# A change to a kernel

A Trainium2 kernel in raw Bass. Each change is traced through the code before it is run; then its result is given, and at the end why.

## The inputs

From the reference program:

~~~python
kernel_name = 'mk_prb_d1_jaxref_r4_09bffb'
_drawn_inputs = setup_inputs
def setup_inputs(seed: int=0):
    np.random.seed(seed)
    _w = jnp.asarray
    def _L0_attn_setup():
        import jax, jax.numpy as jnp
        import numpy as np
        import math
        N_EMBD = 512
        N_HEADS = 16
        HEAD_DIM = N_EMBD // N_HEADS
        CTX = 512
        def alibi_bias(seq_len: int, n_heads: int) -> jnp.ndarray:
            i = jnp.arange(seq_len)[:, None]
            j = jnp.arange(seq_len)[None, :]
            pos = jnp.where(j <= i, (j - i).astype(jnp.float32), 0.0)
            slopes = 2.0 ** (-8.0 / jnp.arange(1, n_heads + 1, dtype=jnp.float32))
            return slopes[:, None, None] * pos[None, :, :]
        def causal_mask(seq_len: int) -> jnp.ndarray:
            i = jnp.arange(seq_len)[:, None]
            j = jnp.arange(seq_len)[None, :]
            return jnp.where(j > i, -jnp.inf, 0.0).astype(jnp.float32)
        key = jax.random.key(seed)
        k_x, k_qkv, k_o = jax.random.split(key, 3)
        scale = 1.0 / math.sqrt(N_EMBD)
        x = jax.random.normal(k_x, (2, CTX, N_EMBD), dtype=jnp.float32)
        W_qkv = jax.random.normal(k_qkv, (N_EMBD, 3 * N_EMBD), dtype=jnp.float32) * scale
        W_o = jax.random.normal(k_o, (N_EMBD, N_EMBD), dtype=jnp.float32) * scale
        return {'x': x, 'W_qkv': W_qkv, 'W_o': W_o}
    _L0_attn_in = _L0_attn_setup()
    def _L0_ffn_setup():
        import jax, jax.numpy as jnp
        import numpy as np
        B, S, H, E = (4, 512, 512, 8)
        key = jax.random.key(seed)
        k_x, k_wg, k_w, k_b = jax.random.split(key, 4)
        x = jax.random.normal(k_x, (B, S, H), dtype=jnp.float32)
        wg = jax.random.normal(k_wg, (H, E), dtype=jnp.float32) * (1.0 / np.sqrt(H))
        W = jax.random.normal(k_w, (E, H, H), dtype=jnp.float32) * (1.0 / np.sqrt(H))
        b = jax.random.normal(k_b, (E, H), dtype=jnp.float32) * 0.01
        return {'x': x, 'wg': wg, 'W': W, 'b': b}
    _L0_ffn_in = _L0_ffn_setup()
    _d = {'L0_attn_x': _L0_attn_in['x'], 'L0_attn_W_qkv': _L0_attn_in['W_qkv'], 'L0_attn_W_o': _L0_attn_in['W_o'], 'L0_ffn_wg': _L0_ffn_in['wg'], 'L0_ffn_W': _L0_ffn_in['W'], 'L0_ffn_b': _L0_ffn_in['b']}
    _x0 = _d['L0_attn_x']
    _d['L0_attn_x'] = jax.random.normal(jax.random.fold_in(jax.random.key(seed), 1), (2, 2048, 512), dtype=_x0.dtype)
    del _x0
    return _d
def setup_inputs(seed=0):
    import zlib
    import numpy as np
    out = dict(_drawn_inputs(seed))
    spreads = {}
    factors = {'L0_ffn_b': 8.0}
    for name, (base, spread) in spreads.items():
        noise = np.random.default_rng([zlib.crc32(name.encode()), seed]).standard_normal(out[name].shape)
        drawn = base * np.exp(spread * noise) if base else spread * noise
        out[name] = jnp.asarray(drawn.astype(out[name].dtype))
    for name, factor in factors.items():
        out[name] = (out[name] * factor).astype(out[name].dtype)
    return out
~~~

## The kernel

This version passes the check below. Parts that the changes do not touch are left out, as marked.

~~~python
from contextlib import ExitStack
import numpy as np
import concourse.bass as bass
from concourse import mybir
from concourse.alu_op_type import AluOpType as ALU
F32 = mybir.dt.float32
F32R = mybir.dt.float32r
BF16 = mybir.dt.bfloat16
I32 = mybir.dt.int32
ACT = mybir.ActivationFunctionType
AX = mybir.AxisListType
P = 128
B, S, D = 2, 2048, 512
H, DH = 16, 32
E = 8
N = B * S
CH = 512
NCH = N // CH
TPC = CH // P
NT = N // P
KC = D // P
HG = P // DH
G = B * H // HG
GB = H // HG
# ... lines 25 to 31 stand in the diff
SCALE = float(np.float32(1.0) / np.sqrt(np.float32(DH)))
SLOPES = [float(np.float32(2.0) ** (np.float32(-8.0) / np.float32(i))) for i in range(1, H + 1)]
ROW_ALIBI = 3 * DH
# ... lines 35 to 83 left out
        last = None
# ... lines 85 to 95 left out
def plan_of(g, last):
    if last:
        return PLAN_LAST, BANKS_LAST
    if isinstance(g, int) and g == 0:
# ... lines 100 to 109 left out
def wait_past(eng, sem, count):
    if not isinstance(count, int) or count > 0:
# ... lines 112 to 116 left out
def prenorm_alibi_attention_plus_top1_experts(nc, x, w_qkv, w_o, w_g, w_e, b_e, out):
# ... lines 118 to 120 left out
    m.q_hi_d = nc.dram_tensor("q_hi_d", [G, P, S], F32).ap()
    m.q_lo_d = nc.dram_tensor("q_lo_d", [G, P, S], F32).ap()
    m.k_hi_d = nc.dram_tensor("k_hi_d", [G, P, S], F32).ap()
    m.k_lo_d = nc.dram_tensor("k_lo_d", [G, P, S], F32).ap()
# ... lines 125 to 131 stand in the diff
    with ExitStack() as held:
        def sb(name, shape, dt):
            return held.enter_context(nc.sbuf_tensor(name, shape, dt))
        m.ident = sb("ident", [P, P], F32)
        m.ident_bf = sb("ident_bf", [P, P], BF16)
# ... lines 137 to 143 stand in the diff
        m.max_shift = sb("max_shift", [P, H * QT], F32)
        project_and_route(nc, m)
        with ExitStack() as c:
            with nc.sbuf_tensor("w_nat", [P, 2, E, KC, D], F32) as m.w_nat:
                pass
            m.q_aug = c.enter_context(nc.sbuf_tensor("q_aug", [P, 2, HG, S], F32R))
            m.k_aug = c.enter_context(nc.sbuf_tensor("k_aug", [P, 2, HG, S], F32R))
            attend(nc, m)
            right = lambda n, s, d: held.enter_context(nc.sbuf_tensor(n, s, d, side="right"))
            m.wo_hi = right("wo_hi", [P, KC, D], F32R)
            m.wo_lo = right("wo_lo", [P, KC, D], F32R)
# ... lines 155 to 157 left out
def project_and_route(nc, m):
    NQK = 2 * D // P
    NG = NQK + TPC
    BANKS = 4
    AHEAD = 6
# ... lines 163 to 169 stand in the diff
        sem = lambda n: c.enter_context(nc.semaphore(n))
        w_f = sb("w_f", [P, KC, 3 * D], F32)
        w_hi = sb("w_hi", [P, KC, 3 * D], F32R)
        w_lo = sb("w_lo", [P, KC, 3 * D], F32R)
# ... lines 174 to 176 left out
        xt = sb("xt", [P, 2, TPC, D], F32)
        xn = sb("xn", [P, 2, TPC, D], F32)
# ... lines 179 to 182 left out
        st_v = sb("st_v", [P, 2, D], F32)
# ... lines 184 to 200 left out
        key_i = sb("key_i", [P, KEYS], I32)
        key_all = sb("key_all", [P, KEYS], F32)
        key_f = sb("key_f", [P, KEYS], F32)
        sk = sb("sk", [P, KEYS], F32)
# ... lines 205 to 211 stand in the diff
        first_f = sb("first_f", [P, QT], F32)
        lg = sb("lg", [P, NT, E], F32)
        lg2 = sb("lg2", [P, NT, E], F32)
        ex = sb("ex", [P, NT, E], F32)
        probs = sb("probs", [P, NT, E], F32)
        cand = sb("cand", [P, NT, E], F32)
        hot = sb("hot", [P, NT, E], F32)
        hot_bf = sb("hot_bf", [P, NT, E], BF16)
        totals = sb("totals", [P, NT, E], F32)
        run = [sb("run0", [P, NT, E], F32), sb("run1", [P, NT, E], F32)]
# ... lines 222 to 227 stand in the diff
        full_f = sb("full_f", [P, NT], F32)
        tile_i = sb("tile_i", [P, SLOT_TILES], I32)
        tile_f = sb("tile_f", [P, SLOT_TILES], F32)
        more_than = sb("more_than", [P, E, NT], F32)
# ... lines 232 to 234 left out
        below = sb("below", [P, SLOT_TILES, E], F32)
        expert = sb("expert", [P, SLOT_TILES], F32)
# ... lines 237 to 241 left out
        log_ps = pb("log_ps", [P, NT, 2 * E], F32)
        rank_ps, total_ps = (trans_ps[:, b, 0:NT * E].rearrange("p (n e) -> p n e", e=E) for b in (0, 1))
# ... lines 244 to 249 left out
        group_done, copied, lo_done = sem("group_done"), sem("copied"), sem("lo_done")
# ... lines 251 to 257 left out
        rows_stored, zeros_stored = sem("rows_stored"), sem("zeros_stored")
# ... lines 259 to 269 left out
        with nc.Block() as block:
            @block.sync
            def _(sp):
# ... lines 273 to 282 left out
                def body(i, half, more):
                    ch = 2 * i + half
                    batch, cc = i // (QC // 2), (i % (QC // 2)) * 2 + half
                    sp.wait_ge(xn_done, (ch + 1) * TPC)
                    sp.dma_start(xn_c[ch], xn[:, half]).then_inc(xn_stored[half], 16)
                    if not isinstance(i, int) or i < NCH // 2 - 1:
                        sp.dma_start(xt[:, half], x_c[ch + 2]).then_inc(x_loaded[half], 16)
                    for e in range(NQK):
                        hi_d, lo_d = (m.q_hi_d, m.q_lo_d) if e < NQK // 2 else (m.k_hi_d, m.k_lo_d)
                        g = batch * GB + e % GB
                        sp.wait_ge(copied, ch * NG + e + 1)
                        sp.dma_start(hi_d[g, :, bass.ts(cc, CH)], st_hi[:, e % BANKS].bitcast(F32)).then_inc(hi_stored[e % BANKS], 16)
                        sp.wait_ge(lo_done, ch * NQK + e + 1)
                        sp.dma_start(lo_d[g, :, bass.ts(cc, CH)], st_lo[:, e % BANKS].bitcast(F32)).then_inc(lo_stored[e % BANKS], 16)
                    for a in range(TPC):
                        sp.wait_ge(copied, ch * NG + NQK + a + 1)
                        sp.dma_start(v_c[ch * TPC + a], st_v[:, a % 2]).then_inc(v_stored[a % 2], 16)
# ... lines 300 to 307 left out
            def _(pool):
# ... lines 309 to 311 left out
                for t in (m.ident, m.ident_bf):
                    nc.gpsimd.affine_select(out=t[:], in_=t[:], compare_op=ALU.not_equal, fill=1.0, base=0,
                                            pattern=[[-1, P]], channel_multiplier=1).then_inc(ident_done, 1)
# ... lines 315 to 319 left out
                for h in range(H):
                    here = slice(h * EIGHTS, (h + 1) * EIGHTS)
                    nc.gpsimd.memset(cols_row[0:1, 0, here], SLOPES[h]).then_inc(cols_set, 1)
                    nc.gpsimd.memset(cols_row[0:1, 1, here], float(h * S)).then_inc(cols_set, 1)
# ... lines 324 to 327 left out
                nc.gpsimd.memset(zero_f[:], 0.0).then_inc(filled, 1)
                nc.gpsimd.memset(tri[:], 1.0).then_inc(made, 1)
                nc.gpsimd.memset(ones_bf[:], 1.0).then_inc(made, 1)
                nc.gpsimd.iota(rank_i[:], [[-1, E]], base=E, channel_multiplier=0).then_inc(made, 1)
                nc.gpsimd.iota(full_i[:], [[P, NT]], base=0, channel_multiplier=0).then_inc(made, 1)
                nc.gpsimd.iota(tile_i[:], [[1, SLOT_TILES]], base=0, channel_multiplier=0).then_inc(made, 1)
                pool.wait_ge(made, 5)
                nc.gpsimd.affine_select(out=tri[:], in_=tri[:], compare_op=ALU.is_gt, fill=0.0, base=0,
                                        pattern=[[1, P]], channel_multiplier=-1).then_inc(made, 1)
                nc.gpsimd.iota(key_i[:], [[1, KEYS]], base=0, channel_multiplier=KEYS).then_inc(tables, 1)
                nc.gpsimd.iota(rel_i[:], [[P, QT]], base=-P * (QT - TPC), channel_multiplier=1).then_inc(tables, 1)
                nc.gpsimd.iota(first_i[:], [[CH, QC], [0, TPC]], base=0, channel_multiplier=0).then_inc(tables, 1)
# ... lines 340 to 347 left out
                nc.gpsimd.tensor_scalar(sk[:], key_f[:], slope_col[:, 0:1], None, ALU.mult).then_inc(tables, 1)
# ... lines 349 to 354 left out
                for h in range(H):
                    nc.gpsimd.tensor_scalar(m.alibi_bias[:, bass.ts(h, QT)], rel_f[:], SLOPES[h], None, ALU.mult)
                    nc.gpsimd.tensor_scalar(shift[:, h // HG, h % HG], first_f[:].rearrange("p (c i) -> p c i", c=QC),
                                            SLOPES[h], None, ALU.mult)
                pool.wait_ge(group_done, 1)
# ... lines 360 to 363 left out
                for r in (0, 1):
                    pool.dma_start(q_row[r], one_f[0:HG * EIGHTS]).then_inc(rows_stored, 16)
                for r in (2, 3, 4, 5):
# ... lines 367 to 380 stand in the diff
                def norm(ch, i, half):
                    for a in range(TPC):
                        if isinstance(ch, int) and ch == 0 and a < TPC - 1:
                            dve.wait_ge(x_first[a], 16)
                        elif a == TPC - 1 or not (isinstance(ch, int) and ch == 0):
# ... lines 386 to 389 left out
                    nc.vector.tensor_tensor(mean2[:], stats[:, :, 1], stats[:, :, 4], ALU.add).then_inc(var_done, 1)
                    nc.vector.tensor_tensor(diff[:], stats[:, :, 1], stats[:, :, 4], ALU.subtract).then_inc(var_done, 1)
                    nc.vector.tensor_tensor(spread[:], stats[:, :, 2], stats[:, :, 5], ALU.add).then_inc(var_done, 1)
                    dve.wait_ge(var_done, v + 3)
                    nc.vector.tensor_scalar(mean[:], mean2[:], 0.5, None, ALU.mult).then_inc(var_done, 1)
                    nc.vector.tensor_tensor(diff_sq[:], diff[:], diff[:], ALU.mult).then_inc(var_done, 1)
                    dve.wait_ge(var_done, v + 5)
                    nc.vector.tensor_scalar(between[:], diff_sq[:], 0.25, EPS, ALU.mult, ALU.add).then_inc(var_done, 1)
                    dve.wait_ge(var_done, v + 6)
                    nc.vector.scalar_tensor_tensor(var_eps[:], spread[:], 1.0 / D, between[:], ALU.mult,
                                                   ALU.add).then_inc(var_done, 1)
# ... lines 401 to 403 left out
                    nc.vector.tensor_tensor(inv_sq[:], inv[:], inv[:], ALU.mult).then_inc(var_done, 1)
                    dve.wait_ge(var_done, v + 9)
                    nc.vector.tensor_tensor(near_one[:], inv_sq[:], var_eps[:], ALU.mult).then_inc(var_done, 1)
                    dve.wait_ge(var_done, v + 10)
                    nc.vector.tensor_scalar(factor[:], near_one[:], -0.5, 1.5, ALU.mult, ALU.add).then_inc(var_done, 1)
                    dve.wait_ge(var_done, v + 11)
                    nc.vector.tensor_tensor(rstd[:], inv[:], factor[:], ALU.mult).then_inc(var_done, 1)
# ... lines 411 to 413 left out
                    for a in range(TPC):
                        nc.vector.tensor_scalar(xn[:, half, a], xt[:, half, a], mean[:, a:a + 1], rstd[:, a:a + 1],
                                                ALU.subtract, ALU.mult).then_inc(xn_done, 1)
# ... lines 417 to 422 left out
                def step(ins):
                    steps[0] += 1
                    ins.then_inc(step_done, 1)
                    dve.wait_ge(step_done, steps[0])
# ... lines 427 to 429 left out
                def shift_logits():
# ... lines 431 to 437 left out
                    v.tensor_tensor(lg[:], lg[:], by_tile(col[:]), ALU.subtract).then_inc(shifted, 1)
# ... lines 439 to 444 left out
                def first_of_largest():
                    step(v.tensor_tensor(cand[:], probs[:], by_tile(m.gate[:]), ALU.is_equal))
                    step(v.tensor_tensor(cand[:], cand[:], rank_f[:].unsqueeze(1).to_broadcast([P, NT, E]), ALU.mult))
                    step(v.tensor_reduce(col[:], cand[:], AX.X, ALU.max))
                    step(v.tensor_tensor(hot[:], cand[:], by_tile(col[:]), ALU.is_equal))
                    v.tensor_copy(hot_bf[:], hot[:]).then_inc(hot_ready, 1)
                def slots():
# ... lines 452 to 455 left out
                    while d < NT:
                        step(v.tensor_copy(run[b][:, 0:d], run[a][:, 0:d]))
                        step(v.tensor_tensor(run[b][:, d:NT], run[a][:, d:NT], run[a][:, 0:NT - d], ALU.add))
                        a, b, d = b, a, 2 * d
                    counts = run[a][:, NT - 1]
                    step(v.tensor_tensor(more_than[:], counts.unsqueeze(2).to_broadcast([P, E, NT]),
                                         full_f[:].unsqueeze(1).to_broadcast([P, E, NT]), ALU.is_gt))
                    step(v.tensor_reduce(tiles[0][:], more_than[:], AX.X, ALU.add))
                    step(v.tensor_copy(start[:], tiles[0][:]))
                    ta, tb, d = 0, 1, 1
                    while d < E:
                        step(v.tensor_copy(tiles[tb][:, 0:d], tiles[ta][:, 0:d]))
                        step(v.tensor_tensor(tiles[tb][:, d:E], tiles[ta][:, d:E], tiles[ta][:, 0:E - d], ALU.add))
                        ta, tb, d = tb, ta, 2 * d
                    step(v.tensor_tensor(start[:], tiles[ta][:], start[:], ALU.subtract))
                    step(v.tensor_scalar(start_row[:], start[:], float(P), None, ALU.mult))
                    step(v.tensor_tensor(place[:], run[a][:], totals[:], ALU.subtract))
                    step(v.tensor_tensor(place[:], rank_ps, place[:], ALU.add))
# ... lines 474 to 480 stand in the diff
                    step(v.tensor_reduce(expert[:], below[:], AX.X, ALU.add))
                    step(v.tensor_scalar(expert[:], expert[:], -1.0, None, ALU.add))
                    step(v.tensor_copy(m.tile_expert[0:1, 0:SLOT_TILES], expert[0:1, :]))
# ... lines 484 to 490 left out
                def body(i, half, more):
                    ch = 2 * i + half
                    if more:
                        norm(ch + 1, i + half, 1 - half)
                    for e in range(NQK):
                        if e == AHEAD and more:
                            low_parts(ch + 1, 1 - half)
                        if not more:
                            route_before(e)
                        dve.wait_ge(copied, ch * NG + e + 1)
                        wait_past(dve, lo_stored[e % BANKS], 16 * (ch * (NQK // BANKS) + e // BANKS))
                        nc.vector.scalar_tensor_tensor(st_lo[:, e % BANKS], group_ps[:, e % BANKS],
                                                       SCALE if e < NQK // 2 else 1.0, st_hi[:, e % BANKS].bitcast(F32),
                                                       ALU.mult, ALU.subtract).then_inc(lo_done, 1)
# ... lines 505 to 519 left out
            def _(act):
# ... lines 521 to 527 left out
                def body(i, half, more):
                    ch = 2 * i + half
                    if more:
                        root_of(ch + 1)
                    act.wait_ge(router_done, ch + 1)
                    nc.scalar.activation(logT[:, bass.ts(ch, CH)], router_ps[0:2 * E, :], ACT.Copy).then_inc(
                        router_copied, 1)
                    for e in range(NQK):
                        if e == AHEAD and more:
                            high_parts(ch + 1, 1 - half)
                        if not more and e == 3:
                            act.wait_ge(shifted, 1)
                            nc.scalar.activation(ex[:], lg[:], ACT.Exp).then_inc(exp_done, 1)
                        act.wait_ge(group_done, ch * NG + e + 1)
                        wait_past(act, hi_stored[e % BANKS], 16 * (ch * (NQK // BANKS) + e // BANKS))
                        nc.scalar.activation(st_hi[:, e % BANKS], group_ps[:, e % BANKS], ACT.Copy,
                                             scale=SCALE if e < NQK // 2 else 1.0).then_inc(copied, 1)
                    for a in range(TPC):
                        act.wait_ge(group_done, ch * NG + NQK + a + 1)
                        wait_past(act, v_stored[a % 2], 16 * (ch * (TPC // 2) + a // 2))
                        nc.scalar.activation(st_v[:, a % 2], group_ps[:, (NQK + a) % BANKS], ACT.Copy).then_inc(copied, 1)
# ... lines 549 to 555 left out
            def _(pe):
# ... lines 557 to 564 left out
                def body(i, half, more):
# ... lines 566 to 573 left out
                    for n in range(NG):
# ... lines 575 to 585 left out
                        if n == 0:
                            wait_past(pe, copied, ch * NG)
# ... lines 588 to 598 left out
                        last.then_inc(group_done, 1)
# ... lines 600 to 604 left out
def attend(nc, m):
    with ExitStack() as c:
        sb = lambda n, s, d: c.enter_context(nc.sbuf_tensor(n, s, d))
        pb = lambda n, s, d: c.enter_context(nc.psum_tensor(n, s, d))
        sem = lambda n: c.enter_context(nc.semaphore(n))
        q_aug, k_aug = m.q_aug, m.k_aug
        v_sb = sb("v_sb", [P, 2, QT, P], F32)
        probs = sb("probs_sb", [P, P_SLOTS, HG, CH], F32)
        pair_sum = sb("pair_sum", [P, 2, HG, CH], F32)
# ... lines 614 to 625 left out
        aug_loaded = [sem("aug_loaded0"), sem("aug_loaded1")]
        first_loaded = [sem(f"first_loaded{cc}") for cc in range(QC - 1)]
        v_loaded = [sem("v_loaded0"), sem("v_loaded1")]
        max_rows_loaded = [sem("max_rows_loaded0"), sem("max_rows_loaded1")]
        y_stored = [sem("y_stored0"), sem("y_stored1")]
        max_scored, max_taken = sem("max_scored"), sem("max_taken")
        max_blank, folded, neg_done, max_turned, max_hi_done, max_lo_done = (
            sem("max_blank"), sem("folded"), sem("neg_done"), sem("max_turned"), sem("max_hi_done"), sem("max_lo_done"))
        bias_ready, scored, exp_done, pv_done, pair_added, pair_used = (
# ... lines 635 to 642 stand in the diff
            step(0, 0, True, False)
            step(1, 1, False, False)
            with eng.Fori(1, G // 2 - 1) as i:
# ... lines 646 to 649 left out
        def base(eng, g, per_group):
            if isinstance(g, int):
                return g * per_group
            r = eng.alloc_register(f"base{nc.next_id()}")
            eng.reg_mov(r, g * per_group)
            return eng.snap(r, min_val=2 * per_group, max_val=G * per_group)
        with nc.Block() as block:
            @block.sync
            def _(sp):
                def load_qk(g, half, here, loaded):
                    gb = g % GB
                    for part, (kk, qq) in enumerate(((m.k_hi_d, m.q_hi_d), (m.k_lo_d, m.q_hi_d), (m.k_hi_d, m.q_lo_d))):
                        rows = slice(part * DH, (part + 1) * DH)
                        for aug, d in ((k_aug, kk), (q_aug, qq)):
                            sp.dma_start(aug[rows, half, :, here].bitcast(F32),
                                         d[g].rearrange("(h d) n -> d h n", d=DH)[:, :, here]).then_inc(loaded, 16)
                    sp.dma_start(k_aug[ROW_ALIBI:ROWS, half, :, here].bitcast(F32),
                                 m.k_rows_d.rearrange("r (g h) n -> g r h n", h=HG)[gb][:, :, here]).then_inc(loaded, 16)
# ... lines 668 to 675 stand in the diff
                    else:
                        load_qk(g, half, slice(0, S), aug_loaded[half])
                    gb = g % GB
                    v_bg = m.v_d.rearrange("(b j p) (g e) -> b g p j e", b=B, p=P, e=P)
                    sp.dma_start(v_sb[:, half], v_bg[g // GB, gb]).then_inc(v_loaded[half], 16)
                    if isinstance(g, int) and g == 0:
                        load_qk(g, half, slice(S - CH, S), aug_loaded[half])
                def max_rows(g, cc, half):
                    n, here = g * QC + cc, slice(cc * CH, (cc + 1) * CH)
                    sp.wait_ge(max_lo_done, n + 1)
                    sp.dma_start(q_aug[ROW_ALIBI:ROW_MAX, half, :, here].bitcast(F32), m.q_rows_d[4:6, :, here]).then_inc(
                        max_rows_loaded[cc % 2], 16)
                    for row, part in ((ROW_MAX, max_hi), (ROW_MAX + 1, max_lo)):
                        for hh in range(HG):
                            sp.dma_start(q_aug[row:row + 1, half, hh, here].bitcast(F32),
                                         part[hh * TPC:(hh + 1) * TPC, cc % 2].bitcast(F32)).then_inc(max_rows_loaded[cc % 2], 16)
                def y_out(g, cc):
                    sp.wait_ge(y_done, g * QC + cc + 1)
                    sp.dma_start(m.y_d[g, :, cc * CH:(cc + 1) * CH], y_sb[:, cc % 2]).then_inc(y_stored[cc % 2], 16)
                def step(g, half, first, last):
                    if first:
# ... lines 697 to 731 left out
                for s in y_stored:
                    sp.wait_ge(s, 16 * G * QC // 2)
                sp.wait_ge(experts_loaded, 16 * E)
            @block.gpsimd
            def _(pool):
                def bias_of(g, half):
# ... lines 738 to 761 stand in the diff
                    nc.gpsimd.tensor_tensor(y_sb[:, cc % 2], y_sb[:, cc % 2], den_sb[:, cc % 2], ALU.mult).then_inc(y_done, 1)
                def step(g, half, first, last):
                    if not last:
                        bias_of(g + 1, 1 - half)
                    exps, used = base(pool, g, NSU), base(pool, g, NPAIR)
                    for p in range(NPAIR + 1):
                        if p in Y_BEFORE_PAIR:
                            back, cc = Y_BEFORE_PAIR[p]
                            if not (first and back):
# ... lines 771 to 779 stand in the diff
                            pool.wait_ge(pair_used, used + (p - 1))
                        for hh in range(HG):
                            pool.wait_ge(exp_done, exps + (r1 * HG + hh + 1))
                            nc.gpsimd.tensor_tensor(pair_sum[:, p % 2, hh], probs[:, s0, hh], probs[:, s1, hh],
                                                    ALU.add).then_inc(pair_added, 1)
# ... lines 785 to 787 left out
            def _(dve):
# ... lines 789 to 797 left out
                def fold(g, cc, units):
# ... lines 799 to 804 left out
                    nc.vector.tensor_tensor(neg_max[:, 0:HG * TPC], m.max_shift[:, bass.ts(n % (GB * QC), HG * TPC)], row_max[:],
# ... lines 806 to 822 left out
                def step(g, half, first, last):
                    events, banks = plan_of(g, last)
                    units = base(dve, g, NMU), None if last else base(dve, g + 1, NMU)
                    for r in range(NR):
                        maxima(events[r], banks, g, units)
                        if r in INVERT_AT:
                            back, cc, k = INVERT_AT[r]
                            if not (first and back):
                                invert(g - back, cc, k)
# ... lines 832 to 836 left out
            def _(act):
                def maxima(events, banks, g):
                    for dg, kind, n in events:
                        if kind == SPLIT:
                            act.wait_ge(max_turned, (g + dg) * QC + n + 1)
                            wait_past(act, max_rows_loaded[n % 2], MAX_ROWS * ((g + dg) * (QC // 2) + n // 2))
                            nc.scalar.activation(max_hi[:, n % 2], max_ps[0:HG * TPC, banks[dg, TURN, n][0], 0:P],
                                                 ACT.Copy).then_inc(max_hi_done, 1)
                def leave(g, cc):
                    act.wait_ge(pv_done, g * NR + LAST_ROUND[cc] + 1)
                    wait_past(act, y_stored[cc % 2], 16 * (g * (QC // 2) + cc // 2))
                    nc.scalar.activation(acc_sb[:, cc % 2], acc_ps[:], ACT.Copy).then_inc(accs_left, 1)
                def step(g, half, first, last):
                    events, banks = plan_of(g, last)
                    act.wait_ge(bias_ready, g + 1)
                    units, rounds, adds = base(act, g, NSU), base(act, g, NR), base(act, g, NPAIR * HG)
                    for r, (cc, jb) in enumerate(ROUNDS):
                        maxima(events[r], banks, g)
                        off = max(0, jb - TPC * cc) * P
                        back, e = earlier_user(r, P_SLOTS, NR)
                        if not (first and back):
                            act.wait_ge(pv_done, rounds + (e + 1 - back * NR))
                            if e in PAIR_OF:
                                act.wait_ge(pair_added, adds + ((PAIR_OF[e] + 1 - back * NPAIR) * HG))
                        dist = jb - TPC * cc + QT - TPC
                        for hh in range(HG):
                            act.wait_ge(scored, units + (r * HG + hh + 1))
                            nc.scalar.activation(probs[:, r % P_SLOTS, hh, off:CH],
                                                 score_ps[:, (r * HG + hh) % S_BANKS, off:CH], ACT.Exp,
                                                 bias=bias[:, half, hh * QT + dist:hh * QT + dist + 1]).then_inc(exp_done, 1)
                        if r in LEAVE_AT:
                            back, done = LEAVE_AT[r]
                            if not (first and back):
                                leave(g - back, done)
# ... lines 871 to 874 left out
            def _(pe):
# ... lines 876 to 891 left out
                def maxima(events, banks, g, half, taken):
                    for dg, kind, n in events:
                        if (dg, kind, n) == (1, UNIT, 0):
                            pe.wait_ge(aug_loaded[1 - half], AUG * ((g + 1) // 2 + 1))
                        if isinstance(g, int) and g == 0 and (dg, kind, n) == (0, UNIT, OF_CHUNK[1][0]):
                            pe.wait_ge(first_loaded[1], AUG)
                        if isinstance(g, int) and g == 0 and (dg, kind, n) == (0, UNIT, OF_CHUNK[QC - 1][0]):
                            pe.wait_ge(aug_loaded[0], AUG)
# ... lines 900 to 953 left out
                def step(g, half, first, last):
                    if first:
                        pe.wait_ge(first_loaded[2], AUG)
                    pe.wait_ge(v_loaded[half], 16 * (g // 2 + 1))
                    exps, adds = base(pe, g, NSU), base(pe, g, NPAIR * HG)
                    taken = base(pe, g, NMU), None if last else base(pe, g + 1, NMU)
                    plan, banks = plan_of(g, last)
                    for r0 in range(0, NR + 2, 2):
                        for r in (r0, r0 + 1) if r0 < NR else ():
                            events = [e for e in plan[r] if e[1] in (UNIT, TURN)]
                            if ROUNDS[r][1] == 0:
                                cc = ROUNDS[r][0]
                                pe.wait_ge(max_rows_loaded[cc % 2], MAX_ROWS * (g * (QC // 2) + cc // 2 + 1))
                            for hh in range(HG):
                                score_unit(half, r, hh, first, exps)
                                maxima(events[len(events) * hh // HG:len(events) * (hh + 1) // HG], banks, g, half, taken)
                        for r in (r0 - 2, r0 - 1) if r0 else ():
                            if has_row_sums(r):
                                row_sums(g, r, exps, adds)
                            value_products(g, half, r, exps)
                pe.wait_ge(first_loaded[0], AUG)
# ... lines 975 to 977 left out
def run_experts(nc, m):
    with ExitStack() as c:
        sb = lambda n, s, d: c.enter_context(nc.sbuf_tensor(n, s, d))
        pb = lambda n, s, d: c.enter_context(nc.psum_tensor(n, s, d))
        sem = lambda n: c.enter_context(nc.semaphore(n))
        wT_hi, wT_lo = (t[:].rearrange("p a h n -> p (a h n)").rearrange("p (e k d) -> p e k d", e=E, k=KC)
                        for t in (m.q_aug, m.k_aug))
        w_nat = [m.w_nat[:, 1, e] for e in range(E // 2)] + [m.w_nat[:, 0, e] for e in range(E // 2)]
        w_order = [*range(E // 2, E), *range(E // 2)]
        bias_all = sb("bias_all", [P, E, D], F32)
        rows = sb("rows", [P, 2, D], F32)
        rT_hi = sb("rT_hi", [P, 2, KC, P], F32R)
        rT_lo = sb("rT_lo", [P, 2, KC, P], F32R)
# ... lines 991 to 997 stand in the diff
        prod_done, y_done = sem("prod_done"), sem("y_rows_done")
        y_stored = [sem("y_rows_stored0"), sem("y_rows_stored1")]
        wo_loaded, wo_hi_done, wo_lo_done, y_loaded = (
            sem("wo_loaded"), sem("wo_hi_done"), sem("wo_lo_done"), sem("y_loaded"))
        NW = E * KC
        WO_AT = 1
        def is_tile(j, n):
            return isinstance(j, int) and j == n
        def tile_pairs(eng, body):
            body(0, 0, 0, True)
            body(1, 0, 1, True)
            with eng.Fori(1, SLOT_TILES // 2) as i:
                body(2 * i, i, 0, True)
# ... lines 1011 to 1043 stand in the diff
                    act.wait_ge(turned, u + 1)
                    nc.scalar.activation(wT_hi[:, w_order[u // KC], u % KC], turn_ps[:, u % 8], ACT.Copy).then_inc(hi_done, 1)
                def high_part(j, half):
                    act.wait_ge(r_turned, j + 1)
# ... lines 1048 to 1050 left out
                def body(j, i, half, more):
                    if more:
                        high_part(j + 1, 1 - half)
                    if is_tile(j, WO_AT):
                        act.wait_ge(wo_loaded, 16)
                        nc.scalar.activation(m.wo_hi[:], m.yT[:, 0], ACT.Copy).then_inc(wo_hi_done, 1)
                high_part(0, 0)
                tile_pairs(act, body)
            @block.vector
            def _(dve):
# ... lines 1061 to 1071 left out
                def body(j, i, half, more):
                    if more:
                        low_part(j + 1, 1 - half)
                    e = dve.value_load(m.tile_expert[0:1, bass.ds(j, 1)], min_val=0, max_val=E - 1)
                    dve.wait_ge(prod_done, j + 1)
                    wait_past(dve, y_stored[half], 16 * i)
                    nc.vector.tensor_tensor(y_rows[:, half], prod_ps[:, half], bias_all[:, e], ALU.add).then_inc(y_done, 1)
                    if is_tile(j, WO_AT):
                        dve.wait_ge(wo_hi_done, 1)
                        nc.vector.tensor_tensor(m.wo_lo[:], m.yT[:, 0], m.wo_hi[:].bitcast(F32),
                                                ALU.subtract).then_inc(wo_lo_done, 1)
                low_part(0, 0)
                dve.wait_ge(b_loaded, 16)
                tile_pairs(dve, body)
            @block.tensor
            def _(pe):
# ... lines 1088 to 1096 left out
                def turn_rows(j, i, half):
                    pe.wait_ge(rows_loaded[half], 16 * (i + 1))
# ... lines 1099 to 1102 left out
                    last.then_inc(r_turned, 1)
                def body(j, i, half, more):
                    if more:
                        turn_rows(j + 1, i + half, 1 - half)
                    e = pe.value_load(m.tile_expert[0:1, bass.ds(j, 1)], min_val=0, max_val=E - 1)
                    pe.wait_ge(r_lo_done, j + 1)
                    wait_past(pe, y_done, j - 1)
                    for k in range(KC):
                        for p, (r_part, w_part) in enumerate(((rT_hi, wT_hi), (rT_lo, wT_hi), (rT_hi, wT_lo))):
                            last = nc.tensor.matmul(prod_ps[:, half], r_part[:, half, k], w_part[:, e, k],
                                                    start=(k == 0 and p == 0), stop=(k == KC - 1 and p == 2))
                    last.then_inc(prod_done, 1)
# ... lines 1115 to 1118 left out
def combine(nc, m):
    BUFS = 4
    with ExitStack() as c:
        sb = lambda n, s, d: c.enter_context(nc.sbuf_tensor(n, s, d))
        pb = lambda n, s, d: c.enter_context(nc.psum_tensor(n, s, d))
        sem = lambda n: c.enter_context(nc.semaphore(n))
# ... lines 1125 to 1137 left out
        with nc.Block() as block:
# ... lines 1139 to 1161 left out
            def _(pool):
                for ch in range(NCH):
                    wait_past(pool, out_done, (ch - BUFS + 1) * TPC)
# ... lines 1165 to 1171 stand in the diff
                for ch in range(NCH):
                    if ch >= Y_BUFS:
                        act.wait_ge(yT_loaded[ch % Y_BUFS], 16 * (ch // Y_BUFS))
# ... lines 1175 to 1177 left out
            def _(dve):
# ... lines 1179 to 1184 left out
                for ch in range(NCH):
                    dve.wait_ge(x_loaded[ch % BUFS], 16 * (ch // BUFS + 1))
                    for a in range(TPC):
# ... lines 1188 to 1192 left out
                        nc.vector.tensor_tensor(r_sb[:, a], attn_ps[:, n % (2 * TPC)], x_sb[:, ch % BUFS, a], ALU.add).then_inc(added, 1)
                        dve.wait_ge(added, n + 1)
                        nc.vector.scalar_tensor_tensor(o_sb[:, ch % 2, a], e_sb[:, ch % BUFS, a],
                                                       m.gate[:, bass.ds(n, 1)], r_sb[:, a],
                                                       ALU.mult, ALU.add).then_inc(out_done, 1)
# ... lines 1198 to 1225 left out
~~~

## The check

Each version is built for the chip and then run in the instruction-level simulator with its race detector on. The run must end, and the outputs must be finite and agree with the reference within bounds. A version can fail by a data race, a semaphore race, a deadlock, NaN or inf, wrong values, a read of memory that it has not written, or a refusal by the build. The simulator fills memory that was never written with NaN and refuses most reads of bytes that still belong to an earlier tile. The race detector takes semaphore waits and drains, with what follows from them, as order. Queue order serves between TensorE's matmuls and transposes, except in the row-tile case below; on another engine it does not order a compute instruction's write after an earlier compute instruction's read, whatever the distance. It also counts as data races, when nothing orders them, two engines on one PSUM bank and 32-partition quadrant, reads included; two matmuls from different row tiles of one tiling mode into one bank and quadrant; and two Pool instructions in which different Q7 cores both read or both write the same 16 partitions, the cores being counted from each operand's start partition. A wait on an engine's compute instruction covers its earlier compute instructions. Most reads of SBUF or PSUM bytes last written under another tensor's name are refused, padding included.

## Change 1, to the kernel above

~~~diff
--- before.py
+++ after.py
@@ -25,7 +25,6 @@
 QT = S // P
 QC = S // CH
 SLOT_TILES = NT + E - 1
-SLOTS = (SLOT_TILES + 1) * P
 Y_BUFS = 2
 EPS = 1e-5
 NEG = -1e30
@@ -125,7 +124,7 @@
     m.v_d = nc.dram_tensor("v_d", [N, D], F32).ap()
     m.xn_d = nc.dram_tensor("xn_d", [N, D], F32).ap()
     m.y_d = nc.dram_tensor("y_d", [G, P, S], F32).ap()
-    m.slot_x_d = nc.dram_tensor("slot_x_d", [SLOTS, D], F32).ap()
+    m.slot_token_d = nc.dram_tensor("slot_token_d", [SLOT_TILES * P, 1], I32).ap()
     m.slot_y_d = nc.dram_tensor("slot_y_d", [SLOT_TILES * P, D], F32).ap()
     m.k_rows_d = nc.dram_tensor("k_rows_d", [4, H, S], F32).ap()
     m.q_rows_d = nc.dram_tensor("q_rows_d", [6, HG, S], F32).ap()
@@ -137,7 +136,7 @@
         m.mask_qk = sb("mask_qk", [P, P], BF16)
         m.mask_kq = sb("mask_kq", [P, P], BF16)
         m.ones = sb("ones", [P, DH], F32)
-        m.slot = sb("slot", [P, NT], I32)
+        m.slot_cell = sb("slot_cell", [P, NT], I32)
         m.gate = sb("gate", [P, NT], F32)
         m.tile_expert = sb("tile_expert", [1, SLOT_TILES + 1], I32)
         m.alibi_bias = sb("alibi_bias", [P, H * QT], F32)
@@ -163,7 +162,6 @@
     NV = 12
     EIGHTS = P // H
     KEYS = S // EIGHTS
-    ZEROED = 2
     with ExitStack() as c:
         sb = lambda n, s, d: c.enter_context(nc.sbuf_tensor(n, s, d))
         pb = lambda n, s, d: c.enter_context(nc.psum_tensor(n, s, d))
@@ -205,7 +203,7 @@
         sk_hi = sb("sk_hi", [P, KEYS], F32R)
         sk_lo = sb("sk_lo", [P, KEYS], F32R)
         one_f = sb("one_f", [P, KEYS], F32)
-        zero_f = sb("zero_f", [P, ZEROED * D], F32)
+        zero_f = sb("zero_f", [P, CH], F32)
         rel_i = sb("rel_i", [P, QT], I32)
         rel_f = sb("rel_f", [P, QT], F32)
         first_i = sb("first_i", [P, QT], I32)
@@ -222,6 +220,9 @@
         place = sb("place", [P, NT, E], F32)
         col = sb("col", [P, NT], F32)
         rcp = sb("rcp", [P, NT], F32)
+        slot = sb("slot_of_token", [P, NT], I32)
+        slot_row = sb("slot_row", [P, NT], I32)
+        slot_tile = sb("slot_tile", [P, NT], I32)
         rank_i = sb("rank_i", [P, E], I32)
         rank_f = sb("rank_f", [P, E], F32)
         full_i = sb("full_i", [P, NT], I32)
@@ -367,14 +368,9 @@
                     pool.dma_start(q_row[r], zero_f[0:HG * EIGHTS, 0:KEYS]).then_inc(rows_stored, 16)
                 pool.dma_start(k_row[0], sk_hi[:].bitcast(F32)).then_inc(rows_stored, 16)
                 pool.dma_start(k_row[1], sk_lo[:].bitcast(F32)).then_inc(rows_stored, 16)
-                slots = m.slot_x_d.rearrange("(n p) d -> p n d", p=P)
-                for n in range(0, SLOTS // P, ZEROED):
-                    if n // ZEROED % 4 == 0:
-                        pool.wait_ge(group_done, NG * (1 + n // (4 * ZEROED)))
-                    k = min(ZEROED, SLOTS // P - n)
-                    pool.dma_start(slots[:, n:n + k, :], zero_f[:, 0:k * D].rearrange("p (n d) -> p n d", d=D)).then_inc(
-                        zeros_stored, 16)
-                pool.wait_ge(zeros_stored, 16 * len(range(0, SLOTS // P, ZEROED)))
+                pool.dma_start(m.slot_token_d.rearrange("(p n) o -> p (n o)", p=P),
+                               zero_f[:, 0:SLOT_TILES].bitcast(I32)).then_inc(zeros_stored, 16)
+                pool.wait_ge(zeros_stored, 16)
                 pool.wait_ge(rows_stored, 16 * 10)
             @block.vector
             def _(dve):
@@ -474,7 +470,10 @@
                     step(v.tensor_tensor(place[:], place[:], start_row[:].unsqueeze(1).to_broadcast([P, NT, E]), ALU.add))
                     step(v.tensor_tensor(place[:], place[:], hot[:], ALU.mult))
                     step(v.tensor_reduce(col[:], place[:], AX.X, ALU.add))
-                    step(v.tensor_copy(m.slot[:], col[:]))
+                    step(v.tensor_copy(slot[:], col[:]))
+                    step(v.tensor_scalar(slot_row[:], slot[:], P - 1, None, ALU.bitwise_and))
+                    step(v.tensor_scalar(slot_tile[:], slot[:], P.bit_length() - 1, None, ALU.logical_shift_right))
+                    step(v.scalar_tensor_tensor(m.slot_cell[:], slot_row[:], float(SLOT_TILES), slot_tile[:], ALU.mult, ALU.add))
                     step(v.tensor_copy(tile_f[:], tile_i[:]))
                     step(v.tensor_tensor(below[:], start[:].unsqueeze(1).to_broadcast([P, SLOT_TILES, E]),
                                          tile_f[:].unsqueeze(2).to_broadcast([P, SLOT_TILES, E]), ALU.is_le))
@@ -635,8 +634,8 @@
             sem("bias_ready"), sem("scored"), sem("probs_ready"), sem("pv_done"), sem("pair_added"), sem("pair_used"))
         experts_loaded = sem("experts_loaded")
         accs_left, inverted, y_done = sem("accs_left"), sem("inverted"), sem("y_done")
-        xn_loaded, slots_stored = [sem("xn_loaded0"), sem("xn_loaded1")], sem("slots_stored")
-        XN_TILES = 4
+        token = pair_sum[:, 1, 0, 0:NT].bitcast(I32)
+        token_made, tokens_stored = sem("token_made"), sem("tokens_stored")
         AUG = 16 * 8
         MAX_ROWS = 16 * (1 + 2 * HG)
         def groups(eng, step):
@@ -668,8 +667,6 @@
                     sp.dma_start(q_aug[ROW_ALIBI:ROWS, half, :, here].bitcast(F32), m.q_rows_d[0:4, :, here]).then_inc(loaded, 16)
                 def load(g, half):
                     wait_past(sp, pv_done, (g - 1) * NR)
-                    if isinstance(g, int) and g == 1:
-                        sp.wait_ge(slots_stored, 16 * NT)
                     if isinstance(g, int) and g == 0:
                         for cc in range(QC - 1):
                             load_qk(g, half, slice(cc * CH, (cc + 1) * CH), first_loaded[cc])
@@ -738,24 +735,11 @@
                     wait_past(pool, exp_done, (g - 1) * NSU)
                     nc.gpsimd.tensor_copy(bias[:, half], m.alibi_bias[:, bass.ts(g % GB, HG * QT)]).then_inc(bias_ready, 1)
                 bias_of(0, 0)
-                xn_t = m.xn_d.rearrange("(n p) d -> p n d", p=P)
-                rows_sb = [buffer[:, 1].bitcast(F32).rearrange("p h (n d) -> p (h n) d", d=D) for buffer in (q_aug, k_aug)]
-                def load_rows(k):
-                    t0 = k * XN_TILES
-                    pool.dma_start(rows_sb[t0 // (NT // 2)][:, t0 % (NT // 2):t0 % (NT // 2) + XN_TILES],
-                                   xn_t[:, t0:t0 + XN_TILES]).then_inc(xn_loaded[k % 2], 16)
-                pool.wait_ge(aug_loaded[0], AUG)
-                pool.wait_ge(max_rows_loaded[0], MAX_ROWS)
-                load_rows(0)
-                def to_slots(k):
-                    if k + 1 < NT // XN_TILES:
-                        load_rows(k + 1)
-                    pool.wait_ge(xn_loaded[k % 2], 16 * (k // 2 + 1))
-                    for t in range(k * XN_TILES, (k + 1) * XN_TILES):
-                        pool.indirect_dma_start(
-                            m.slot_x_d, bass.IndirectOffsetOnAxis(ap=m.slot[:, t:t + 1], axis=0),
-                            rows_sb[t // (NT // 2)][:, t % (NT // 2)], None).then_inc(slots_stored, 16)
-                pieces = {0: range(0, 3), 1: range(3, 4), 2: range(4, NT // XN_TILES)}
+                nc.gpsimd.iota(token, [[P, NT]], base=0, channel_multiplier=1).then_inc(token_made, 1)
+                pool.wait_ge(token_made, 1)
+                for t in range(NT):
+                    pool.indirect_dma_start(m.slot_token_d, bass.IndirectOffsetOnAxis(ap=m.slot_cell[:, t:t + 1], axis=0),
+                                            token[:, t:t + 1], None).then_inc(tokens_stored, 16)
                 def normalise(g, cc):
                     n = g * QC + cc
                     pool.wait_ge(inverted, (n + 1) * QUARTERS)
@@ -771,9 +755,8 @@
                                 normalise(g - back, cc)
                         if p == NPAIR:
                             break
-                        if first:
-                            for k in pieces.get(p, []):
-                                to_slots(k)
+                        if first and p == 1:
+                            pool.wait_ge(tokens_stored, 16 * NT)
                         r1 = PAIR_LAST[p]
                         s0, s1 = (r1 - 1) % P_SLOTS, r1 % P_SLOTS
                         if not (first and p < 2):
@@ -991,7 +974,8 @@
         y_rows = sb("y_rows", [P, 2, D], F32)
         turn_ps = pb("turn_ps", [P, 8, D], F32)
         prod_ps = turn_ps[:, 2:4]
-        b_loaded = sem("b_loaded")
+        slot_token = sb("slot_token", [P, SLOT_TILES], I32)
+        b_loaded, tokens_loaded = sem("b_loaded"), sem("tokens_loaded")
         rows_loaded = [sem("rows_loaded0"), sem("rows_loaded1")]
         turned, hi_done, lo_done = sem("w_turned"), sem("w_hi_done2"), sem("w_lo_done2")
         r_turned, r_hi_done, r_lo_done = sem("r_turned"), sem("r_hi_done"), sem("r_lo_done")
@@ -1011,33 +995,37 @@
                 body(2 * i + 1, i, 1, True)
             body(SLOT_TILES - 1, SLOT_TILES // 2, 0, False)
         with nc.Block() as block:
-            x_t = m.slot_x_d.rearrange("(n p) d -> n p d", p=P)
-            y_t = m.slot_y_d.rearrange("(n p) d -> n p d", p=P)
+            y_t = m.slot_y_d.rearrange("(p n) d -> n p d", p=P)
             @block.sync
             def _(sp):
                 sp.dma_start(bias_all[:], m.b_e.partition_broadcast(P)).then_inc(b_loaded, 16)
-                sp.dma_start(rows[:, 0], x_t[0]).then_inc(rows_loaded[0], 16)
-                sp.dma_start(rows[:, 1], x_t[1]).then_inc(rows_loaded[1], 16)
                 def body(j, i, half, more):
-                    if more:
-                        sp.wait_ge(r_turned, j + 1)
-                        sp.dma_start(rows[:, half], x_t[j + 2]).then_inc(rows_loaded[half], 16)
+                    sp.wait_ge(y_done, j + 1)
+                    sp.dma_start(y_t[j], y_rows[:, half]).then_inc(y_stored[half], 16)
                 tile_pairs(sp, body)
-                sp.wait_ge(rows_loaded[1], 16 * (SLOT_TILES // 2 + 1))
+                sp.wait_ge(y_stored[0], 16 * ((SLOT_TILES + 1) // 2))
+                sp.wait_ge(y_stored[1], 16 * (SLOT_TILES // 2))
             @block.gpsimd
             def _(pool):
+                def gather(j):
+                    pool.indirect_dma_start(rows[:, j % 2], None, m.xn_d,
+                                            bass.IndirectOffsetOnAxis(ap=slot_token[:, j:j + 1], axis=0)).then_inc(
+                                                rows_loaded[j % 2], 16)
+                pool.dma_start(slot_token[:], m.slot_token_d.rearrange("(p n) o -> p (n o)", p=P)).then_inc(tokens_loaded, 16)
+                pool.wait_ge(tokens_loaded, 16)
+                gather(0)
+                gather(1)
                 pool.dma_start(m.yT[:, 0], m.w_o.rearrange("(k p) n -> p k n", p=P)).then_inc(wo_loaded, 16)
                 pool.dma_start(m.yT[:, 1], y_chunk(m, 1)).then_inc(y_loaded, 16)
-                def body(j, i, half, more):
-                    pool.wait_ge(y_done, j + 1)
-                    pool.dma_start(y_t[j], y_rows[:, half]).then_inc(y_stored[half], 16)
-                    if is_tile(j, WO_AT):
+                for j in range(2, SLOT_TILES):
+                    pool.wait_ge(r_turned, j - 1)
+                    gather(j)
+                    if j - 2 == WO_AT:
                         pool.wait_ge(wo_lo_done, 1)
                         pool.dma_start(m.yT[:, 0], y_chunk(m, 0)).then_inc(y_loaded, 16)
-                tile_pairs(pool, body)
                 pool.wait_ge(y_loaded, 16 * Y_BUFS)
-                pool.wait_ge(y_stored[0], 16 * ((SLOT_TILES + 1) // 2))
-                pool.wait_ge(y_stored[1], 16 * (SLOT_TILES // 2))
+                pool.wait_ge(rows_loaded[0], 16 * ((SLOT_TILES + 1) // 2))
+                pool.wait_ge(rows_loaded[1], 16 * (SLOT_TILES // 2))
             @block.scalar
             def _(act):
                 for u in range(NW):
@@ -1165,7 +1153,7 @@
                     for a in range(TPC):
                         pool.indirect_dma_start(
                             e_sb[:, ch % BUFS, a], None, m.slot_y_d,
-                            bass.IndirectOffsetOnAxis(ap=m.slot[:, bass.ds(ch * TPC + a, 1)], axis=0)).then_inc(
+                            bass.IndirectOffsetOnAxis(ap=m.slot_cell[:, bass.ds(ch * TPC + a, 1)], axis=0)).then_inc(
                                 e_loaded[ch % BUFS], 16)
             @block.scalar
             def _(act):
~~~

### Trace

1. Hunks in order.
- `SLOTS` removed.
- DRAM `slot_x_d` becomes `slot_token_d` [4992,1] I32 (SLOT_TILES = 32+8-1 = 39).
- `m.slot` becomes `m.slot_cell`.
- `ZEROED` removed; `zero_f` becomes [128,512].
- New I32 tiles `slot`, `slot_row`, `slot_tile`.
- Zero fill: one DMA to `slot_token_d`, wait `zeros_stored` 16.
- VectorE computes `slot_cell` from `slot`.
- `attend`: `token` views `pair_sum[:, 1, 0, 0:NT]`; semaphores `token_made`, `tokens_stored`.
- Sync wait on `slots_stored` removed.
- Pool: row scatter replaced by iota plus 32 scatters; the waits on `aug_loaded[0]` and `max_rows_loaded[0]` go.
- Pool waits `tokens_stored` at `first and p == 1`.
- `run_experts`: `slot_token`, `tokens_loaded`; `y_t` as `(p n)`; stores move to sync, gathers from `xn_d` to Pool.
- `combine` indexes with `slot_cell`.

2. Zero fill. `zero_f[:, 0:39]` as I32 is 156 bytes per partition; the destination `(p n) o -> p (n o)` is [128,39], all 4992 rows. The other use, `zero_f[0:HG * EIGHTS, 0:KEYS]`, needs KEYS = 2048/8 = 256 of 512 columns. Is the memset complete before this DMA? The `filled` wait is in omitted lines; the printed `q_row` DMA reads `zero_f` earlier on the same queue, so whatever wait precedes it precedes the new DMA too. The removed loop took `group_done` waits with it, which paced DMAs that read only `zero_f` and wrote only `slot_x_d`. `pool.wait_ge(zeros_stored, 16)` closes the write before Pool leaves the block.

3. `slot_cell`. `step` makes each instruction wait for its predecessor, so the chain `slot`, `slot_row`, `slot_tile`, `slot_cell` is ordered. `P - 1` = 127, shift 7. Slot 0 gives cell 0; slot 300 gives row 44, tile 2, cell 44·39+2 = 1718; slot 4991 gives 127·39+38 = 4991, the last row. The map is one-to-one on 0..4991. The Trainium skill, page "DVE: scalar operands, raw-bit mode, write accounting and state across instructions", states that AND and logical shifts are exact in raw-bit mode, the immediate being a raw pattern; both are I32 to I32 with integer immediates. The multiply-add runs in fp32 on values far under 2^24, with both SBUF inputs starting at partition 0.

4. Can a slot exceed 4991? Tiles per expert are ceil(count/128), with counts summing to 4096. Eight ceilings sum to at most 32+7 = 39, so the highest tile is 38.

5. The `token` alias. The iota writes 32 words per partition into `pair_sum[:, 1, 0]`, value p + 128·t, which is row `(n p)` of `xn_d`. It is written and read under the name `pair_sum`. `pool.wait_ge(token_made, 1)` precedes the scatters. Who overwrites these bytes? The add into `pair_sum[:, p % 2, hh]` at p = 1, hh = 0 of g = 0. Just before it stands `pool.wait_ge(tokens_stored, 16 * NT)` = 512, the total of 32 scatters, so all reads have ended. p = 0 writes half 0 only. That wait also covers the iota against the add. The PE's `row_sums` reads after `pair_added`, by when the add has rewritten all CH columns. The wait needs the p = 1 trip to pass the `p == NPAIR` break; the old `pieces` ran at p = 0, 1, 2 at the same place, so NPAIR exceeds 2.

6. Scatters. 32 DMAs write `slot_token_d` with no wait among them. Cells are unique across tokens by step 3, so no two write one element; the old code had the same form on `slot_x_d` rows. Each moves one 4-byte element per partition, I32 to I32, issued from GpSimd. `m.slot_cell` is written in the previous block, as `m.slot` was; the old first read came later, and the only new dependence is on the block boundary, which `bias_of(0, 0)` already relies on to read `m.alibi_bias`, though VectorE's write ends with a `step` wait as well.

7. Pool neighbours. The iota follows `bias_of(0, 0)` and precedes `bias_of(1, 1)`. The iota output starts at partition 0, as do `bias` and `m.alibi_bias`, so each Q7 core keeps its own 16 partitions, and the tensors differ.

8. Removed waits. `slots_stored` kept `load(1, 1)` off half 1 of `q_aug`/`k_aug` while it staged rows; that staging is gone. Did it also order semaphore increments? `load(1, 1)` increments `aug_loaded[1]` and `v_loaded[1]`, group 0 uses index 0, so no counts mix. Pool's waits on `aug_loaded[0]` and `max_rows_loaded[0]` preceded `load_rows(0)`; later Pool work reads `probs` behind `exp_done` and `y_sb` behind `inverted`, and needs neither. The sync `step` body is left out.

9. Gathers in `run_experts`. `slot_token[p, j]` is row p·39+j, the token of slot row p, tile j; unfilled cells hold 0 and fetch token 0, finite data. `tokens_loaded` 16 precedes `gather(0)`. For j = 2, `r_turned` ≥ 1 means tile 0 is transposed and `rows[:, 0]` is free; j = 20 waits 19, tile 18; j = 38 waits 37, tile 36. This equals the old rule, `j + 1` for tile `j + 2`. On `rows_loaded[half]`, gather j issues only after the PE passed the wait for j-2, so one DMA per semaphore is in flight. PE waits: tile 0 16, tile 38 (i = 19) 320. Totals: 20 even gathers give 320, 19 odd give 304, matching the final waits 16·20 and 16·19. The dropped spare load of tile 39 had no PE consumer, as `more` is False at j = 38.

10. Deadlock around `wo_lo_done`? Pool waits for it after `gather(3)`. VectorE raises it in body(1), after `low_part(2)`, `prod_done` 2 and `wo_hi_done`. These need tiles 0 to 2, and PE body(1) runs `turn_rows(2)` first, needing gather 2, already issued. `wo_loaded` is issued before the loop. No dependence on gather 4 exists. The overwrite of `m.yT[:, 0]` follows VectorE's read, which followed ScalarE's through `wo_hi_done`. `y_loaded` is awaited at its total, 32.

11. Stores on sync. `y_done` ≥ j+1 precedes reading `y_rows[:, half]`; VectorE's `wait_past(dve, y_stored[half], 16 * i)` guards reuse, unchanged. Totals are 320 and 304. `y_t[j]` under `(p n)` writes row p·39+j, 2 KiB contiguous per partition, exactly the cell `combine` gathers. All 39 tiles are stored. Inside `Fori`, j is a register, as it was for Pool's `y_t[j]`; rows of different j are disjoint.

12. Space. `zero_f` shrinks by 2 KiB, three tiles add 384 bytes, and `slot_token` adds 156 bytes; the `run_experts` total cannot be formed from the printed lines. Semaphores: `attend` loses one, `run_experts` gains one.

13. Weighing. Indices agree between scatter, gather, store and combine, and every count matches its increments. The riskiest new access is the p = 1 add over `token` while scatters read it, closed by `pool.wait_ge(tokens_stored, 16 * NT)`. Residual risks are builder acceptance of the integer operations and single-element scatters, and waits in omitted sync lines. The forecast is a pass.

Verdict before the run: it passes the check (chance of passing: 77 in 100).

### Result

The version passed the check. It also gave the right result on a Trainium2 chip.

## Why change 1 passed

A near version was refused by the build:

~~~text
ValueError: Your last dimension for slot_token_d ap.ap=[[1, 128], [128, 40]] isn't contiguous! This results in O(n) DMAs for 1 element each. Fix or silence with `dma_start(..., allow_slow_non_contiguous=True)` or `with nc.allow_non_contiguous_dma(reason=...)`, which add [1, 1] padding
  line 1206, in kernel: prenorm_alibi_attention_plus_top1_experts(nc, *args)
  line 156, in prenorm_alibi_attention_plus_top1_experts: run_experts(nc, m)
  line 1003, in run_experts: @block.gpsimd
  line 1009, in _: pool.dma_start(slot_token[:], m.slot_token_d.rearrange("(n p) o -> p (n o)", p=P)).then_inc(tokens_loaded, 16)
~~~

From that version to this one (the hunks that bear on the fault; 6 others are left out):

~~~diff
--- before.py
+++ after.py
@@ -469,5 +471,8 @@
                     step(v.tensor_tensor(place[:], place[:], hot[:], ALU.mult))
                     step(v.tensor_reduce(col[:], place[:], AX.X, ALU.add))
-                    step(v.tensor_copy(m.slot[:], col[:]))
+                    step(v.tensor_copy(slot[:], col[:]))
+                    step(v.tensor_scalar(slot_row[:], slot[:], P - 1, None, ALU.bitwise_and))
+                    step(v.tensor_scalar(slot_tile[:], slot[:], P.bit_length() - 1, None, ALU.logical_shift_right))
+                    step(v.scalar_tensor_tensor(m.slot_cell[:], slot_row[:], float(SLOT_TILES), slot_tile[:], ALU.mult, ALU.add))
                     step(v.tensor_copy(tile_f[:], tile_i[:]))
                     step(v.tensor_tensor(below[:], start[:].unsqueeze(1).to_broadcast([P, SLOT_TILES, E]),
@@ -734,5 +739,5 @@
                 pool.wait_ge(token_made, 1)
                 for t in range(NT):
-                    pool.indirect_dma_start(m.slot_token_d, bass.IndirectOffsetOnAxis(ap=m.slot[:, t:t + 1], axis=0),
+                    pool.indirect_dma_start(m.slot_token_d, bass.IndirectOffsetOnAxis(ap=m.slot_cell[:, t:t + 1], axis=0),
                                             token[:, t:t + 1], None).then_inc(tokens_stored, 16)
                 def normalise(g, cc):
@@ -991,5 +996,5 @@
             body(SLOT_TILES - 1, SLOT_TILES // 2, 0, False)
         with nc.Block() as block:
-            y_t = m.slot_y_d.rearrange("(n p) d -> n p d", p=P)
+            y_t = m.slot_y_d.rearrange("(p n) d -> n p d", p=P)
             @block.sync
             def _(sp):
@@ -1007,5 +1012,5 @@
                                             bass.IndirectOffsetOnAxis(ap=slot_token[:, j:j + 1], axis=0)).then_inc(
                                                 rows_loaded[j % 2], 16)
-                pool.dma_start(slot_token[:], m.slot_token_d.rearrange("(n p) o -> p (n o)", p=P)).then_inc(tokens_loaded, 16)
+                pool.dma_start(slot_token[:], m.slot_token_d.rearrange("(p n) o -> p (n o)", p=P)).then_inc(tokens_loaded, 16)
                 pool.wait_ge(tokens_loaded, 16)
                 gather(0)
@@ -1149,5 +1154,5 @@
                         pool.indirect_dma_start(
                             e_sb[:, ch % BUFS, a], None, m.slot_y_d,
-                            bass.IndirectOffsetOnAxis(ap=m.slot[:, bass.ds(ch * TPC + a, 1)], axis=0)).then_inc(
+                            bass.IndirectOffsetOnAxis(ap=m.slot_cell[:, bass.ds(ch * TPC + a, 1)], axis=0)).then_inc(
                                 e_loaded[ch % BUFS], 16)
             @block.scalar
~~~

The fragile place is the load of `slot_token_d` into `slot_token`. The near version numbered cells tile·128 + row and loaded with `"(n p) o -> p (n o)"`. The message prints that pattern as `[[1, 128], [128, 40]]`: each partition reads 40 single elements, 128 apart. The rule that refuses it comes from the message: in this raw Bass kernel the build rejects a plain DMA whose last dimension is not contiguous unless it is explicitly allowed. The Trainium skill, page "DMA: Bandwidth & Descriptors", gives the reason: such a dimension costs one descriptor per element.

This version loads with `"(p n) o -> p (n o)"`, so partition p reads 39 adjacent elements from row p·39. That view is right only because VectorE writes `m.slot_cell` as `slot_row` · `SLOT_TILES` + `slot_tile`; slot 300 (row 44, tile 2) becomes cell 1718.

The same numbering holds in the three other places: the scatter indexes with `m.slot_cell`, `y_t` under `"(p n) d -> n p d"` stores tile j, partition p at row p·39 + j, and `combine` gathers with `m.slot_cell`. Leaving one of them in the old numbering would pair tokens with wrong rows (not run). The near version with the refusal silenced is also not run.

The trace in hindsight. Steps 3, 9 and 11 decided it, by carrying cell p·39 + j through scatter, load, store and `combine`. The trace never tested the `slot_token` load for a contiguous last dimension, the point on which the near version was refused; it checked contiguity only for `y_t[j]`.

Steps 2 (`filled` wait), 5 (`row_sums`, NPAIR), 8 (sync `step` body) and 10 (`low_part`) rested on left-out lines; step 6 assumed that the block boundary orders `m.slot_cell`, and step 12 formed no total. The result settles these and the doubts of step 13: the build accepts the integer operations and single-element scatters, the space suffices, and no race was reported.

To carry over. When a change adds a DRAM table of one-element rows and loads it into SBUF by a plain DMA, write out the step of the last dimension of the rearranged view and check that it is 1. If the rows are renumbered to make it so, follow one index by hand through every scatter, store and gather that uses the numbering.
